# RWKV time and channel mixing, then cross-attention and layer normalisation

A Trainium2 kernel in raw Bass, and a series of changes to it. Each change is traced through the code, then its result is given.

The batch of 32 is handled as `G` = 4 groups of `GB` = 8 rows, and SP, Pool, ACT, DVE and PE each run their own instruction stream over those groups. `part_one(a, c, f)` works on up to three groups at once: projections and mixes for `a`, gating, channel mixing and query/key/value for `c`, and the final residual and norm for `f`. `part_two(r, a)` then interleaves 16 recurrence steps of group `r` (`spread`, `recur`, `read_state`, `gather`) with 16 attention steps of group `a` (`scores`, `maxima`, `less_max`, `exps`, `turn_probs`, `probs`, `values`, `averages`). SBUF and PSUM buffers are fixed and reused in one to four slots. All ordering between engines comes from explicit semaphores, most with thresholds that count up by group and step.

## The inputs

The reference program's inputs, by name, type and shape:

~~~text
x: float32 [32, 64, 256]
ctx_2048: float32 [32, 64, 256]
mask_Bx1xSxS2_ff0: float32 [32, 1, 64, 64]
L0_xattn_ln1_w: float32 [256]
L0_xattn_ln1_b: float32 [256]
L0_xattn_ln2_w: float32 [256]
L0_xattn_ln2_b: float32 [256]
L0_xattn_maa_x: float32 [256]
L0_xattn_maa_w1: float32 [256, 160]
L0_xattn_maa_w2: float32 [5, 32, 256]
L0_xattn_maa_stack: float32 [1, 5, 256]
L0_xattn_time_decay: float32 [256]
L0_xattn_td_w1: float32 [256, 64]
L0_xattn_td_w2: float32 [64, 256]
L0_xattn_u: float32 [32, 8, 1]
L0_xattn_Wr: float32 [256, 256]
L0_xattn_Wk: float32 [256, 256]
L0_xattn_Wv: float32 [256, 256]
L0_xattn_Wg: float32 [256, 256]
L0_xattn_Wo: float32 [256, 256]
L0_xattn_gn_w: float32 [256]
L0_xattn_gn_b: float32 [256]
L0_xattn_ffn_maa_k: float32 [256]
L0_xattn_ffn_maa_r: float32 [256]
L0_xattn_Wfk: float32 [256, 256]
L0_xattn_Wfr: float32 [256, 256]
L0_xattn_Wfv: float32 [256, 256]
L1_xattn_Wq: float32 [256, 256]
L1_xattn_bq: float32 [256]
L1_xattn_Wk: float32 [256, 64]
L1_xattn_bk: float32 [64]
L1_xattn_Wv: float32 [256, 64]
L1_xattn_bv: float32 [64]
L1_xattn_Wo: float32 [256, 256]
L1_xattn_bo: float32 [256]
L1_xattn_gamma: float32 [256]
L1_xattn_beta: float32 [256]
~~~

## The kernel

This version passes the check below. Parts that the changes do not touch are left out, as marked.

~~~python
import concourse.bass as bass
from concourse import mybir
from contextlib import ExitStack
B, L, E, H, S = 32, 64, 256, 32, 8
P = 128
GB = 8
G = B // GB
T = GB * L
NT = T // P
DM, DD = 32, 64
KVH, GR = 8, 4
NST = 16
WEIGHTS = [("w1", 5 * DM), ("td1", DD), ("Wv", E), ("Wk", E), ("Wr", E), ("Wg", E), ("Wo", E), ("Wfk", E),
           ("Wfr", E), ("Wfv", E), ("Q", E), ("K", E), ("V", KVH * S), ("O", E)]
W_AT, W_ALL = {}, 0
for _n, _w in WEIGHTS:
    W_AT[_n] = (W_ALL, _w)
    W_ALL += _w
W_FIRST = W_AT["Wo"][0]
VECS = ["ln1_w", "ln1_b", "ln2_w", "ln2_b", "maa_x", "st0", "st1", "st2", "st3", "st4", "decay", "u",
        "gn_w", "gn_b", "fk", "fr", "bq", "bk"]
VI = {n: i for i, n in enumerate(VECS)}
C_ID, C_R, C_S, C_SUM, C_CEN, NCONST = 0, 1, 9, 17, 18, 19
C_AVG = NCONST * P
C_SPR = C_AVG + H // 2
C_ALL = C_SPR + 2 * P
M_G, M_K, M_X, NMASK = 0, 4, 8, 10
NSET = 8
NROW = 3 * E + KVH * S
def xattn_kernel(nc, x, ctxT, srows, s0_in, mask, wpack, w2a, w2b, td2, vecs, consts, masks, rows, out):
    f32 = mybir.dt.float32
    ALU = mybir.AluOpType
    ACT = mybir.ActivationFunctionType
    AX = mybir.AxisListType
    MUL, ADD, SUB, MAX = ALU.mult, ALU.add, ALU.subtract, ALU.max
    es = ExitStack()
    with es:
        def sb(name, shape):
            return es.enter_context(nc.sbuf_tensor(name, shape, f32))
        Wt = sb("Wt", [P, 2, W_ALL])
        w2at = sb("w2at", [P, E])
        w2bt = sb("w2bt", [DM, E])
        td2t = sb("td2t", [DD, E])
        vt = sb("vt", [P, 2, len(VECS)])
        Ct = sb("Ct", [P, C_ALL])
        mk = sb("mk", [P, NMASK])
        rowt = sb("rowt", [P, NROW])
        qsc = sb("qsc", [P, GR])
        qbi = sb("qbi", [P, 2, GR])
        kbi = sb("kbi", [P, 2, 4])
        bvx = sb("bvx", [P, 2, 4, S])
        gnh = sb("gnh", [P, 2, 2])
        eps5 = sb("eps5", [P, 1])
        mhalf = sb("mhalf", [P, NT])
        marks = sb("marks", [P, 3])
        minus = sb("minus", [P, NT])
        epst = [sb(f"epst{k}", [P, NT]) for k in range(3)]
        xt = sb("xt", [P, NT, E])
        ct = sb("ct", [P, 2, GB, L])
        s0t = sb("s0t", [P, 2, GB, S])
        mt = sb("mt", [P, GB, L])
        stats = [sb(f"stats{k}", [P, NT, 6]) for k in range(3)]
        mv = [sb(f"mv{k}", [P, NT, 2]) for k in range(3)]
        rs = [sb(f"rs{k}", [P, 4, NT]) for k in range(3)]
        xn = sb("xn", [P, NT, E])
# ... lines 66 to 76 left out
        kT = sb("kT", [P, 2, GB, L])
        rT = sb("rT", [P, 2, GB, L])
        thg = sb("thg", [P, 2, T])
        g2 = sb("g2", [P, 2, T])
        uv = sb("uv", [P, 2, T])
        aS = sb("aS", [P, 2, GB, L])
        Sr = sb("Sr", [P, 3, GB, L])
        pr = sb("pr", [P, 2, GB, L])
        oc = sb("oc", [P, 2, T])
        sq = sb("sq", [P, 2, T])
        hid = sb("hid", [P, NT, E])
        vs = sb("vs", [P, NT, H])
        rg = sb("rg", [P, NT, H])
        meps = sb("meps", [P, NT, H])
        cb = sb("cb", [P, 2, GB, L])
        xc = sb("xc", [P, 2, GB, L + 1])
        qd = sb("qd", [P, 2, GB, GR, L])
        kd = sb("kd", [P, 2, GB, 4, L])
        Vd = sb("Vd", [P, GB, 4, 2, S + 1])
        nmx = sb("nmx", [P, 3, 8])
        ri2 = sb("ri2", [P, 2, 8])
        On = sb("On", [P, GB, 2, 8, S])
        x3 = sb("x3", [P, NT, E])
        zt = xmx
        ew = xmx
        sc, dx, ex, PTs = (xm[j] for j in range(4))
        bank = [es.enter_context(nc.psum_tensor(f"bank{i}", [P, 512], f32)) for i in range(8)]
        def b(i, kind=None):
            if kind == "time":
                return bank[i][:, :].rearrange("p (b l) -> p b l", l=L)
            if kind == "token":
                return bank[i][:, :].rearrange("p (t e) -> p t e", e=E)
            return bank[i][:, :]
        def W(n, kh, a=0, w=None):
            at, width = W_AT[n]
            return Wt[:, kh, at + a:at + a + (width if w is None else w)]
        def vec(n, h):
            return vt[:, h, VI[n]:VI[n] + 1]
        def C(i):
            return Ct[:, i * P:(i + 1) * P]
        def as_time(t):
            return t.rearrange("p (b l) -> p b l", l=L)
        def as_tokens(t):
            return t[:, :, :, :].rearrange("p h b l -> p (h b l)").rearrange("p (t e) -> p t e", e=E)
        def as_tok2(t):
            return t[:, :, :].rearrange("p h n -> p (h n)").rearrange("p (t e) -> p t e", e=E)
# ... lines 123 to 125 left out
        VR, SCB, PTB, OB, RO = (0, 1), (2, 3), (4, 5), 6, 7
        XXX = [(j, h) for h in range(2) for j in range(4)] + [(4, 0), (4, 1)]
        def sem(n):
            return es.enter_context(nc.semaphore(n))
# ... lines 130 to 136 left out
        q_mr = [sem(f"q_mr{k}") for k in range(3)]
        q_nm = [sem(f"q_nm{k}") for k in range(3)]
        a_xn = [sem(f"a_xn{k}") for k in range(3)]
        p_xT = [sem(f"p_xT{k}") for k in range(2)]
        a_xs = [sem(f"a_xs{k}") for k in range(2)]
        d_row = [sem(f"d_row{k}") for k in range(2)]
        d_sx = [sem(f"d_sx{k}") for k in range(2)]
        (d_xm0, p_h1, a_h1, p_xx, d_tj, q_xm, p_td1, a_hw, p_td2, a_ew, a_w, p_v, a_v, p_k, a_k, p_r, a_r,
         p_g, a_th, d_g2, d_z, p_us, d_uv) = map(sem, (
             "d_xm0 p_h1 a_h1 p_xx d_tj q_xm p_td1 a_hw p_td2 a_ew a_w p_v a_v p_k a_k p_r a_r "
             "p_g a_th d_g2 d_z p_us d_uv").split())
        (p_vr, d_s0, d_a, d_sc, q_pr, p_rd, p_o, a_oc, a_sq) = map(sem, "p_vr d_s0 d_a d_sc q_pr p_rd p_o a_oc a_sq".split())
        (p_var, a_vs, q_rg, p_rg, a_rg, p_sp, d_t1, d_t2, d_og, p_wo, d_x1, d_mixc, p_fk, a_rk, a_kk, p_fr, a_tr, p_fv, d_y1,
         d_hid, q_hb, p_hT, a_hT, ld_h, p_q, a_qd, p_K, d_kd, p_V, d_V) = map(sem, (
             "p_var a_vs q_rg p_rg a_rg p_sp d_t1 d_t2 d_og p_wo d_x1 d_mixc p_fk a_rk a_kk p_fr a_tr p_fv d_y1 "
             "d_hid q_hb p_hT a_hT ld_h p_q a_qd p_K d_kd p_V d_V").split())
        (p_s, d_ms, d_mx, q_dx, a_ex, p_pt, a_pt, p_av, d_ri2, d_on, p_ot, a_ot, p_w1, d_x3, q_fg, q_fb) = map(sem, (
            "p_s d_ms d_mx q_dx a_ex p_pt a_pt p_av d_ri2 d_on p_ot a_ot p_w1 d_x3 q_fg q_fb").split())
        block = es.enter_context(nc.Block())
        @block.sync
        def _(sp):
            def load_x(g):
                sp.dma_start(xt[:, :, :], x[bass.ds(g, 1), :, :, :].rearrange("a p t e -> (a p) t e")).then_inc(ld_x, 16)
            def load_c(g):
                sp.dma_start(ct[:, :, :, :], ctxT[bass.ds(g, 1), :, :, :, :].rearrange("a p h b l -> (a p) h b l")).then_inc(ld_c, 16)
            def load_s(g):
                sp.dma_start(s0t[:, :, :, :], s0_in[bass.ds(g, 1), :, :, :, :].rearrange("a p h b j -> (a p) h b j")).then_inc(ld_s, 16)
            def load_m(g):
                for h in range(2):
                    sp.dma_start(mt[h * L:(h + 1) * L, :, :],
                                 mask[bass.ds(g, 1), :, :, :].rearrange("a l b s -> (a l) b s")).then_inc(ld_m, 16)
            def store(g):
                sp.wait_ge(q_fb, g * NT + NT)
                sp.dma_start(out[bass.ds(g, 1), :, :, :].rearrange("a p t e -> (a p) t e"), x3[:, :, :]).then_inc(st_out, 16)
            def load_h(g):
                sp.dma_start(hid[:, :, :], x[bass.ds(g, 1), :, :, :].rearrange("a p t e -> (a p) t e")).then_inc(ld_h, 16)
# ... lines 173 to 211 left out
        def _(pool):
            eng = nc.gpsimd
            def rstd(k, g):
                pool.wait_ge(d_mv[k], g * NT + NT)
                if k < 2:
                    pool.wait_ge(a_xn[k], g * NT)
                eng.tensor_tensor(rs[k][:, 0, :], mv[k][:, :, 1], epst[k][:, :], ADD).then_inc(q_ve[k], 1)
                pool.wait_ge(q_ve[k], g + 1)
                eng.tensor_tensor(rs[k][:, 1, :], rs[k][:, 0, :], mhalf[:, :], ALU.pow).then_inc(q_rs[k], 1)
                pool.wait_ge(q_rs[k], g + 1)
                eng.tensor_tensor(rs[k][:, 2, :], rs[k][:, 1, :], mv[k][:, :, 0], MUL).then_inc(q_mr[k], 1)
                pool.wait_ge(q_mr[k], g + 1)
                eng.tensor_tensor(rs[k][:, 3, :], rs[k][:, 2, :], minus[:, :], MUL).then_inc(q_nm[k], 1)
            def add_mixes(g, first, end):
                for n in range(first, end):
                    j, h = XXX[n]
                    pool.wait_ge(d_tj, g * 10 + n + 1)
                    if n == 0:
                        pool.wait_ge(p_g, g * 2)
                    eng.tensor_tensor(xm[j][:, h, :, :], tj[:, n % 2, :, :], xs[:, h, :, 1:L + 1], ADD).then_inc(q_xm, 1)
            def head_rstd(g):
                pool.wait_ge(a_vs, g + 1)
                eng.tensor_tensor(rg[:, :, :], vs[:, :, :], meps[:, :, :], ALU.pow).then_inc(q_rg, 1)
            def read_state(g, t):
                pool.wait_ge(d_sc, g * NST + t + 1)
                if t == 0:
                    pool.wait_ge(a_r, g * 2 + 2)
                    pool.wait_ge(p_rd, g * NST)
                if t >= 2:
                    pool.wait_ge(p_rd, g * NST + t - 1)
                eng.tensor_tensor(pr[:, t % 2, :, :], Sr[:, t % 3, :, :], rT[:, t // 8, :, :], MUL).then_inc(q_pr, 1)
            def less_max(g, t):
                pool.wait_ge(d_mx, g * NST + t + 1)
                if t >= 2:
                    pool.wait_ge(a_ex, g * NST + t - 1)
                eng.tensor_tensor(dx[:, t % 2, :, :], sc[:, t % 2, :, :],
                                  nmx[:, t % 3, :].unsqueeze(2).to_broadcast([P, 8, L]), ADD).then_inc(q_dx, 1)
            def residual(g):
                pool.wait_ge(d_hid, g * 2 + 2)
                pool.wait_ge(p_hT, g * 2 + 2)
                eng.tensor_tensor(hid[:, :, :], hid[:, :, :], rowt[:, 0:E].unsqueeze(1).to_broadcast([P, NT, E]), ADD).then_inc(q_hb, 1)
            def finish(g):
                for t in range(NT):
                    pool.wait_ge(a_xn[2], g * NT + t + 1)
                    eng.tensor_tensor(x3[:, t, :], x3[:, t, :], rowt[:, E:2 * E], MUL).then_inc(q_fg, 1)
                    pool.wait_ge(q_fg, g * NT + t + 1)
                    eng.tensor_tensor(x3[:, t, :], x3[:, t, :], rowt[:, 2 * E:3 * E], ADD).then_inc(q_fb, 1)
            def part_one(a, c, f):
                if a is not None:
                    rstd(0, a)
                if c is not None:
                    head_rstd(c)
                if f is not None:
                    rstd(2, f)
                if a is not None:
                    add_mixes(a, 0, 6)
                if c is not None:
                    rstd(1, c)
                if a is not None:
                    add_mixes(a, 6, 10)
                if f is not None:
                    finish(f)
                if c is not None:
                    residual(c)
            def part_two(r, a):
                for t in range(NST):
                    if r is not None:
                        read_state(r, t)
                    if a is not None:
                        less_max(a, t)
            pool.wait_ge(d_const, NSET)
            pool.wait_ge(ld_v, 64)
            part_one(0, None, None)
            part_two(0, None)
# ... lines 286 to 295 left out
        def _(act):
# ... lines 297 to 302 left out
            def norm(k, g, dst, src):
                act.wait_ge(q_nm[k], g + 1)
                for t in range(NT):
                    eng.activation(dst[:, t, :], src[:, t, :], ACT.Identity, bias=rs[k][:, 3, t:t + 1],
                                   scale=rs[k][:, 1, t:t + 1]).then_inc(a_xn[k], 1)
            def affine(k, g, dst, banks):
                for h in range(2):
                    act.wait_ge(p_xT[k], g * 2 + h + 1)
                    eng.activation(dst[:, h, :, 1:L + 1], b(banks[h], "time"), ACT.Identity, bias=vec(f"ln{k + 1}_b", h),
                                   scale=vec(f"ln{k + 1}_w", h)).then_inc(a_xs[k], 1)
            def copies(g, made, sig, banks, dst):
                for h in range(2):
                    act.wait_ge(made, g * 2 + h + 1)
                    eng.activation(dst[:, h, :, :], b(banks[h], "time"), ACT.Copy).then_inc(sig, 1)
            def half_out(g, h):
                act.wait_ge(p_o, g * 2 + h + 1)
                if h == 0:
                    act.wait_ge(p_fv, g * 2)
                eng.activation(oc[:, h, :], b(RO), ACT.Copy).then_inc(a_oc, 1)
                eng.activation(sq[:, h, :], b(RO), ACT.Square).then_inc(a_sq, 1)
            def exps(g, t):
                act.wait_ge(q_dx, g * NST + t + 1)
                if t >= 2:
                    act.wait_ge(p_pt, g * NST + t - 1)
                eng.activation(ex[:, t % 2, :, :], dx[:, t % 2, :, :], ACT.Exp).then_inc(a_ex, 1)
            def probs(g, t):
                act.wait_ge(p_pt, g * NST + t + 1)
                if t >= 2:
                    act.wait_ge(p_av, g * NST + t - 1)
                eng.activation(PTs[:, t % 2, :, :], b(PTB[t % 2], "time"), ACT.Copy).then_inc(a_pt, 1)
            def turned(f):
                for c in range(2):
                    act.wait_ge(p_ot, f * 2 + c + 1)
                    eng.activation(cb[:, :, 4 * c:4 * c + 4, :],
                                   bank[OTB[c]][:, :].rearrange("p (b g l) -> p g b l", b=4, g=2), ACT.Copy).then_inc(a_ot, 1)
            def part_one(a, c, f):
                if c is not None:
                    half_out(c, 1)
                if f is not None:
                    act.wait_ge(p_q, (f + 1) * 2)
                    turned(f)
                if a is not None:
                    act.wait_ge(ld_x, a * 16 + 16)
                    act.wait_ge(p_xT[0], a * 2)
                    norm(0, a, xn, xt)
                if c is not None:
                    act.wait_ge(p_var, c + 1)
                    act.wait_ge(q_rg, c)
                    eng.activation(vs[:, :, :], bank[VAR][:, 0:NT * H].rearrange("p (t k) -> p t k", k=H), ACT.Identity,
                                   bias=eps5[:, :]).then_inc(a_vs, 1)
                if a is not None:
                    act.wait_ge(d_xm0, a * 2)
                    act.wait_ge(q_xm, a * 10)
                    affine(0, a, xs, XA)
                if c is not None:
                    act.wait_ge(p_rg, c + 1)
                    if f is not None:
                        act.wait_ge(p_w1, f * 2 + 2)
                    eng.activation(cb[0:H, 0, :, :], bank[RGB][0:H, :].rearrange("p (b l) -> p b l", l=L), ACT.Copy).then_inc(a_rg, 1)
                if a is not None:
                    act.wait_ge(p_h1, a * 2 + 1)
                    act.wait_ge(p_td2, a * 2)
                    eng.activation(h1a[:, :], b(H1[0]), ACT.Tanh).then_inc(a_h1, 1)
                    act.wait_ge(p_h1, a * 2 + 2)
                    eng.activation(h1b[:, :], bank[H1[1]][0:DM, :], ACT.Tanh).then_inc(a_h1, 1)
                if f is not None:
                    norm(2, f, x3, x3)
                if c is not None:
                    act.wait_ge(d_og, c * 2 + 2)
                    norm(1, c, as_tok2(oc), hid)
                if a is not None:
                    act.wait_ge(p_td1, a + 1)
                    act.wait_ge(p_xx, a * 10 + 8)
                    eng.activation(hw, bank[TD1][0:DD, :], ACT.Tanh).then_inc(a_hw, 1)
                    act.wait_ge(d_sc, a * NST)
                    for h in range(2):
                        act.wait_ge(p_td2, a * 2 + h + 1)
                        eng.activation(ew[:, h, :, :], b(TD2[h], "time"), ACT.Exp, bias=vec("decay", h)).then_inc(a_ew, 1)
                        act.wait_ge(a_ew, a * 2 + h + 1)
                        eng.activation(wS[:, h, :, 1:L], ew[:, h, :, 0:L - 1], ACT.Exp, scale=-1.0).then_inc(a_w, 1)
# ... lines 383 to 388 left out
                if c is not None:
                    act.wait_ge(d_mixc, c * 4 + 4)
                    for h in range(2):
                        act.wait_ge(p_fk, c * 2 + h + 1)
                        eng.activation(cb[:, h, :, :], b(FKB[h], "time"), ACT.Relu).then_inc(a_rk, 1)
                        act.wait_ge(a_rk, c * 2 + h + 1)
                        eng.activation(cb[:, h, :, :], cb[:, h, :, :], ACT.Square).then_inc(a_kk, 1)
                if a is not None:
                    act.wait_ge(d_a, a * NST)
                    act.wait_ge(d_z, a * 2)
                    copies(a, p_k, a_k, KB, kT)
                if c is not None:
                    for i in range(2):
                        act.wait_ge(p_fr, c * 2 + i + 1)
                        eng.activation(oc[:, i, :], b(FRB[i]), ACT.Tanh, scale=0.5).then_inc(a_tr, 1)
                if a is not None:
                    act.wait_ge(q_pr, a * NST)
# ... lines 406 to 410 left out
                if c is not None:
                    act.wait_ge(p_fv, c * 2 + 2)
                    for h in range(2):
                        act.wait_ge(p_hT, c * 2 + h + 1)
                        eng.activation(cb[:, h, :, :], b(HTB[h], "time"), ACT.Copy).then_inc(a_hT, 1)
                    act.wait_ge(p_s, c * NST)
                    for h in range(2):
                        act.wait_ge(p_q, c * 2 + h + 1)
                        for i in range(GR):
                            eng.activation(qd[:, h, :, i, :], b(QB[h], "time"), ACT.Identity, bias=qbi[:, h, i:i + 1],
                                           scale=qsc[:, i:i + 1]).then_inc(a_qd, 1)
            def part_two(r, a):
                for t in range(NST):
                    if a is not None:
                        if t >= 1:
                            probs(a, t - 1)
                        exps(a, t)
                    if r is not None and t == 9:
                        half_out(r, 0)
                if a is not None:
                    probs(a, NST - 1)
            act.wait_ge(d_const, NSET)
            act.wait_ge(d_set, 10)
            part_one(0, None, None)
            part_two(0, None)
            part_one(1, 0, None)
            part_two(1, 0)
            with act.Fori(2, G) as g:
                part_one(g, g - 1, g - 2)
                part_two(g, g - 1)
            part_one(None, G - 1, G - 2)
            part_two(None, G - 1)
            act.wait_ge(p_q, G * 2)
# ... lines 444 to 446 left out
        def _(dve):
            eng = nc.vector
            def moments(k, g, src, ready=None):
                for t in range(NT):
                    if ready is not None and t % 2 == 0:
                        dve.wait_ge(ready, g * 2 + t // 2 + 1)
                    eng.bn_stats(stats[k][:, t, :], src[:, t, :]).then_inc(d_bn[k], 1)
                dve.wait_ge(d_bn[k], g * NT + NT)
                if k < 2:
                    dve.wait_ge(q_nm[k], g)
                eng.tensor_copy(marks[:, k:k + 1], stats[k][:, NT - 1, 0:1])
                for t in range(NT):
                    eng.bn_aggr(mv[k][:, t, :], stats[k][:, t, :]).then_inc(d_mv[k], 1)
# ... lines 460 to 465 left out
            def mix(k, g, h, dst, shifted, src, name, sig):
                dve.wait_ge(d_sx[k], g * 2 + h + 1)
                eng.scalar_tensor_tensor(dst, shifted[:, h, :, :], vec(name, h), src[:, h, :, 1:L + 1], MUL, ADD).then_inc(sig, 1)
            def scaled_shifts(g, first, end):
                for n in range(first, end):
                    j, h = XXX[n]
                    dve.wait_ge(p_xx, g * 10 + n + 1)
                    if n >= 2:
                        dve.wait_ge(q_xm, g * 10 + n - 1)
                    eng.scalar_tensor_tensor(tj[:, n % 2, :, :], b(n % 4, "time"), vec(f"st{j}", h), sx[:, h, :, :],
                                             ADD, MUL).then_inc(d_tj, 1)
            def recur(g, t):
                h, j = divmod(t, 8)
                n = g * NST + t
                eng.tensor_copy(aS[:, t % 2, :, 0], s0t[:, h, :, j]).then_inc(d_s0, 1)
                dve.wait_ge(p_vr, n + 1)
                eng.tensor_tensor(aS[:, t % 2, :, 1:L], b(t % 2, "time")[:, :, 0:L - 1], kT[:, h, :, 0:L - 1], MUL).then_inc(d_a, 1)
                if t == 0:
                    dve.wait_ge(a_w, g * 2 + 2)
                    dve.wait_ge(q_pr, g * NST)
                if t >= 3:
                    dve.wait_ge(q_pr, n - 2)
                dve.wait_ge(d_a, n + 1)
                dve.wait_ge(d_s0, n + 1)
                fl = "p b l -> p (b l)"
                eng.tensor_tensor_scan(Sr[:, t % 3, :, :].rearrange(fl), wS[:, h, :, :].rearrange(fl),
                                       aS[:, t % 2, :, :].rearrange(fl), 0.0, MUL, ADD).then_inc(d_sc, 1)
            def maxima(g, t):
                n = g * NST + t
                dve.wait_ge(p_s, n + 1)
                if t == 0:
                    dve.wait_ge(ld_m, g * 32 + 32)
                if t >= 2:
                    dve.wait_ge(q_dx, n - 1)
                eng.tensor_tensor(sc[:, t % 2, :, :], b(SCB[t % 2], "time"),
                                  mt[:, t // 2, :].unsqueeze(1).to_broadcast([P, 8, L]), ADD).then_inc(d_ms, 1)
                dve.wait_ge(d_ms, n + 1)
                if t >= 3:
                    dve.wait_ge(q_dx, n - 2)
                eng.tensor_reduce(nmx[:, t % 3, :], sc[:, t % 2, :, :], AX.X, MAX, negate=True).then_inc(d_mx, 1)
            def averages(g, t):
                n = g * NST + t
                dve.wait_ge(p_av, n + 1)
                o = bank[OB][:, 0:8 * (S + 1)].rearrange("p (k d) -> p k d", d=S + 1)
                eng.reciprocal(ri2[:, t % 2, :], o[:, :, S]).then_inc(d_ri2, 1)
                dve.wait_ge(d_ri2, n + 1)
                eng.tensor_tensor(On[:, t // 2, t % 2, :, :], o[:, :, 0:S],
                                  ri2[:, t % 2, :].unsqueeze(2).to_broadcast([P, 8, S]), MUL).then_inc(d_on, 1)
            def finish(g):
                dve.wait_ge(ld_c, min_c(g))
                for c in range(2):
                    dve.wait_ge(p_w1, g * 2 + c + 1)
                    dve.wait_ge(q_hb, g + 1)
                    eng.tensor_tensor(x3[:, 2 * c:2 * c + 2, :], b(W1B[c], "token"), hid[:, 2 * c:2 * c + 2, :], ADD).then_inc(d_x3, 1)
                moments(2, g, x3, d_x3)
            def min_c(g):
                return G * 16 if isinstance(g, int) else (g + 2) * 16
            def part_one(a, c, f):
                if a is not None:
                    dve.wait_ge(ld_x, a * 16 + 16)
                    moments(0, a, xt)
                    shifts(0, a, sx, xs, 1)
                    dve.wait_ge(p_us, a * 2)
                    dve.wait_ge(a_w, a * 2)
                    for h in range(2):
                        mix(0, a, h, xmx[:, h, :, :], sx, xs, "maa_x", d_xm0)
                if f is not None:
                    finish(f)
                if c is not None:
                    dve.wait_ge(p_s, c * NST)
                    for h in range(2):
                        dve.wait_ge(p_K, c * 2 + h + 1)
                        for i in range(4):
                            eng.tensor_scalar(kd[:, h, :, i, :], b(KEY[h], "time"), mk[:, M_K + i:M_K + i + 1], kbi[:, h, i:i + 1],
                                              MUL, ADD).then_inc(d_kd, 1)
                    for h in range(2):
                        dve.wait_ge(p_sp, c * 2 + h + 1)
                        dve.wait_ge(a_oc, c * 2 + h + 1)
                        eng.tensor_tensor(oc[:, h, :], oc[:, h, :], b(SPR[h]), MUL).then_inc(d_t1, 1)
                        dve.wait_ge(d_t1, c * 2 + h + 1)
                        eng.tensor_scalar(oc[:, h, :], oc[:, h, :], gnh[:, h, 0:1], gnh[:, h, 1:2], MUL, ADD).then_inc(d_t2, 1)
                        dve.wait_ge(d_t2, c * 2 + h + 1)
                        eng.tensor_tensor(sq[:, h, :], g2[:, h, :], oc[:, h, :], MUL).then_inc(d_og, 1)
                    dve.wait_ge(p_V, c + 1)
                    for i in range(2):
                        eng.scalar_tensor_tensor(
                            Vd[:, :, :, i, 0:S], b(VAL).rearrange("p (b k x d) -> p b k x d", b=GB, k=4, x=2)[:, :, :, i, :],
                            mk[:, M_X + i:M_X + i + 1], bvx[:, i, :, :].unsqueeze(1).to_broadcast([P, GB, 4, S]),
                            MUL, ADD).then_inc(d_V, 1)
                if a is not None:
                    scaled_shifts(a, 0, 6)
                if c is not None:
                    dve.wait_ge(ld_h, c * 16 + 16)
                    for i in range(2):
                        dve.wait_ge(p_wo, c * 2 + i + 1)
                        eng.tensor_tensor(hid[:, 2 * i:2 * i + 2, :], b(WOB[i], "token"), hid[:, 2 * i:2 * i + 2, :], ADD).then_inc(d_x1, 1)
                    moments(1, c, hid, d_x1)
                if a is not None:
# ... lines 564 to 576 left out
                if c is not None:
                    for i in range(2):
                        dve.wait_ge(a_tr, c * 2 + i + 1)
                        dve.wait_ge(p_fv, c * 2 + i + 1)
                        eng.scalar_tensor_tensor(sq[:, i, :], oc[:, i, :], 1.0, b(FVB[i]), ADD, MUL).then_inc(d_y1, 1)
                        dve.wait_ge(d_y1, c * 2 + i + 1)
                        dve.wait_ge(a_xn[1], c * NT + 2 * i + 2)
                        eng.scalar_tensor_tensor(hid[:, 2 * i:2 * i + 2, :], sq[:, i, :].rearrange("p (t e) -> p t e", e=E), 0.5,
                                                 hid[:, 2 * i:2 * i + 2, :], MUL, ADD).then_inc(d_hid, 1)
                if a is not None:
                    for h in range(2):
                        dve.wait_ge(a_th, a * 2 + h + 1)
                        eng.scalar_tensor_tensor(g2[:, h, :], thg[:, h, :], 1.0, b(GTB[h]), ADD, MUL).then_inc(d_g2, 1)
                    for h in range(2):
                        dve.wait_ge(p_us, a * 2 + h + 1)
                        dve.wait_ge(a_v, a * 2 + h + 1)
                        dve.wait_ge(p_o, a * 2)
                        eng.tensor_tensor(uv[:, h, :], b(UB[h]), vT[:, h, :, :].rearrange("p b l -> p (b l)"), MUL).then_inc(d_uv, 1)
                    dve.wait_ge(ld_s, a * 16 + 16)
            def part_two(r, a):
                for t in range(NST):
                    if r is not None:
                        recur(r, t)
                    if a is not None:
                        maxima(a, t)
                        if t >= 3:
                            averages(a, t - 3)
                if a is not None:
                    for t in range(NST - 3, NST):
                        averages(a, t)
            eng.memset(wS[:, :, :, 0], 0.0).then_inc(d_const, 1)
            eng.memset(eps5[:, :], 1e-5).then_inc(d_const, 1)
            eng.memset(mhalf[:, :], -0.5).then_inc(d_const, 1)
            eng.memset(meps[:, :, :], -0.5).then_inc(d_const, 1)
            eng.memset(minus[:, :], -1.0).then_inc(d_const, 1)
            for k in range(3):
                eng.memset(epst[k][:, :], (1e-5, 1e-5, 1e-6)[k]).then_inc(d_const, 1)
            dve.wait_ge(ld_v, 64)
            eng.tensor_scalar(qsc[:, :], mk[:, M_G:M_G + 4], float(S) ** -0.5, None, MUL).then_inc(d_set, 1)
            dve.wait_ge(d_set, 1)
            for h in range(2):
                eng.tensor_scalar(qbi[:, h, :], qsc[:, :], vec("bq", h), None, MUL).then_inc(d_set, 1)
                eng.tensor_scalar(kbi[:, h, :], mk[:, M_K:M_K + 4], vec("bk", h), None, MUL).then_inc(d_set, 1)
                bv = rowt[:, 3 * E:NROW].rearrange("p (k x d) -> p k x d", k=4, x=2)
                eng.tensor_scalar(bvx[:, h, :, :], bv[:, :, h, :], mk[:, M_X + h:M_X + h + 1], None, MUL).then_inc(d_set, 1)
            eng.tensor_scalar(gnh[:, :, :], vt[:, :, VI["gn_w"]:VI["gn_w"] + 2], 0.5, None, MUL).then_inc(d_set, 1)
# ... lines 623 to 637 left out
        def _(pe):
            mm = nc.tensor.matmul
            def turn(k, g, src, banks, sig):
                for h in range(2):
                    for t in range(NT):
                        i = nc.tensor.transpose(bank[banks[h]][:, t * P:(t + 1) * P], src[:, t, h * P:(h + 1) * P], C(C_ID))
                    i.then_inc(sig, 1)
            def channels(o, lhs, rhs, sig, m=None):
                for kh in range(2):
                    i = mm(o, lhs(kh), rhs(kh), start=(kh == 0), stop=(kh == 1))
                i.then_inc(sig, 1)
            def full(o, name, src, h, sig):
                channels(b(o, "time"), lambda kh: W(name, kh, h * P, P), lambda kh: src[:, kh, :, :], sig)
            def tokens(o, lhs, name, sig):
                for t in range(2):
                    for kh in range(2):
                        i = mm(b(o, "token")[:, t, :], lhs(t, kh), W(name, kh), start=(kh == 0), stop=(kh == 1))
                i.then_inc(sig, 1)
# ... lines 656 to 663 left out
            def spread(g, t):
                if t == 0:
                    pe.wait_ge(d_g2, g * 2 + 2)
                elif t == 1:
                    pe.wait_ge(d_uv, g * 2 + 1)
                else:
                    pe.wait_ge(d_a, g * NST + t - 1)
                mm(b(t % 2, "time"), C(C_R + t % 8), vT[:, t // 8, :, :], start=True, stop=True).then_inc(p_vr, 1)
            def gather(g, t):
                h, j = divmod(t, 8)
                if j == 0:
                    pe.wait_ge(d_uv, g * 2 + h + 1)
                    if h == 0:
                        pe.wait_ge(a_hT, g * 2)
                    else:
                        pe.wait_ge(a_sq, g * 2 + 1)
                    mm(b(RO), C(C_CEN), uv[:, h, :], start=True, stop=False)
                pe.wait_ge(q_pr, g * NST + t + 1)
                i = mm(b(RO, "time"), C(C_S + j), pr[:, t % 2, :, :], start=False, stop=(j == 7))
                i.then_inc(p_rd, 1)
                if j == 7:
                    pe.wait_ge(p_rd, g * NST + t + 1)
                    pe.nop().then_inc(p_o, 1)
            def scores(g, t, r):
                bb, h = divmod(t, 2)
                if t == 0:
                    if r is not None:
                        pe.wait_ge(d_uv, r * 2 + 2)
                        pe.wait_ge(d_g2, r * 2 + 2)
                    pe.wait_ge(a_qd, g * 8 + 8)
                    pe.wait_ge(d_kd, g * 8 + 8)
                if t >= 2:
                    pe.wait_ge(d_ms, g * NST + t - 1)
                for i in range(2):
                    m = mm(bank[SCB[t % 2]][:, 256 * i:256 * i + 256], qd[:, h, bb, 2 * i:2 * i + 2, :].rearrange("p g l -> p (g l)"),
                           kd[:, h, bb, :, :].rearrange("p k s -> p (k s)"), start=True, stop=True)
                m.then_inc(p_s, 1)
            def turn_probs(g, t):
                pe.wait_ge(a_ex, g * NST + t + 1)
                if t >= 2:
                    pe.wait_ge(a_pt, g * NST + t - 1)
                for i in range(4):
                    m = nc.tensor.transpose(bank[PTB[t % 2]][:, i * P:(i + 1) * P],
                                            ex[:, t % 2, 2 * i:2 * i + 2, :].rearrange("p k s -> p (k s)"), C(C_ID))
                m.then_inc(p_pt, 1)
            def values(g, t):
                bb, h = divmod(t, 2)
                pe.wait_ge(a_pt, g * NST + t + 1)
                if t == 0:
                    pe.wait_ge(d_V, g * 2 + 2)
                if t >= 1:
                    pe.wait_ge(d_on, g * NST + t)
                for i in range(4):
                    m = mm(bank[OB][:, 18 * i:18 * i + 18], PTs[:, t % 2, 2 * i:2 * i + 2, :].rearrange("p k s -> p (k s)"),
                           Vd[:, bb, 2 * h + i % 2, :, :].rearrange("p x d -> p (x d)"), start=True, stop=True)
                m.then_inc(p_av, 1)
# ... lines 720 to 727 left out
            def project_output(g):
                for c in range(2):
                    pe.wait_ge(a_ot, g * 2 + c + 1)
                    tokens(W1B[c], lambda t, gp: cb[:, gp, 4 * c + 2 * t:4 * c + 2 * t + 2, :].rearrange("p b l -> p (b l)"), "O", p_w1)
            def tok(src, c):
                return lambda t, kh: src[:, kh, (2 * c + t) * P:(2 * c + t + 1) * P]
            def part_one(a, c, f):
                if f is not None:
                    turn_output(f)
                if c is not None:
                    pe.wait_ge(a_sq, c * 2 + 2)
                    for t in range(NT):
                        for h in range(2):
                            at = t * H + h * H // 2
                            i = mm(bank[VAR][:, at:at + H // 2], sq[:, h, t * P:(t + 1) * P], Ct[:, C_AVG:C_AVG + H // 2],
                                   start=True, stop=True)
                    i.then_inc(p_var, 1)
                if f is not None:
                    project_output(f)
                if a is not None:
                    pe.wait_ge(a_xn[0], a * NT + NT)
                    pe.wait_ge(d_a, a * NST)
                    turn(0, a, xn, XA, p_xT[0])
                if c is not None:
                    pe.wait_ge(ld_w2, 16)
                    pe.wait_ge(ld_c, c * 16 + 16)
                    if f is not None:
                        pe.wait_ge(d_x3, f * 2 + 1)
                        pe.wait_ge(a_ot, f * 2 + 2)
                    for h in range(2):
                        channels(b(KEY[h], "time"), lambda kh: W("K", kh, h * P, P), lambda kh: ct[:, kh, :, :], p_K)
                    pe.wait_ge(q_rg, c + 1)
                    pe.wait_ge(a_vs, c + 1)
                    for t in range(NT):
                        i = nc.tensor.transpose(bank[RGB][0:H, t * P:(t + 1) * P], rg[:, t, :], C(C_ID))
                    i.then_inc(p_rg, 1)
                if a is not None:
                    pe.wait_ge(d_xm0, a * 2 + 2)
                    if c is not None and f is not None:
                        pe.wait_ge(d_ms, a * NST - NST)
                    channels(b(H1[0], "time"), lambda kh: W("w1", kh, 0, P), lambda kh: xmx[:, kh, :, :], p_h1)
                    channels(as_time(bank[H1[1]][0:DM, :]), lambda kh: W("w1", kh, P, DM), lambda kh: xmx[:, kh, :, :], p_h1)
                if c is not None:
                    pe.wait_ge(a_rg, c + 1)
                    if f is not None:
                        pe.wait_ge(d_x3, f * 2 + 2)
                    for h in range(2):
                        mm(b(SPR[h], "time"), Ct[0:H, C_SPR + h * P:C_SPR + (h + 1) * P], cb[0:H, 0, :, :],
                           start=True, stop=True).then_inc(p_sp, 1)
                    pe.wait_ge(d_kd, c * 8 + 4)
                    for bb in range(GB):
# ... lines 779 to 787 left out
                if c is not None:
                    pe.wait_ge(d_og, c * 2 + 2)
                    pe.wait_ge(d_kd, c * 8 + 8)
                    for i in range(2):
# ... lines 792 to 809 left out
                if c is not None:
                    pe.wait_ge(d_mixc, c * 4 + 2)
                    pe.wait_ge(d_x1, c * 2 + 2)
                    for h in range(2):
                        channels(b(FKB[h]), lambda kh: W("Wfk", kh, h * P, P), lambda kh: oc[:, kh, :], p_fk)
# ... lines 815 to 818 left out
                if c is not None:
                    pe.wait_ge(d_mixc, c * 4 + 4)
                    pe.wait_ge(a_xs[1], c * 2 + 2)
                    for i in range(2):
# ... lines 823 to 828 left out
                if c is not None:
                    pe.wait_ge(a_kk, c * 2 + 2)
                    for i in range(2):
                        tokens(FVB[i], tok(cb[:, :, :, :].rearrange("p h b l -> p h (b l)"), i), "Wfv", p_fv)
# ... lines 833 to 837 left out
                if c is not None:
                    pe.wait_ge(d_hid, c * 2 + 2)
                    pe.wait_ge(a_tr, c * 2 + 2)
                    turn(1, c, hid, HTB, p_hT)
                if a is not None:
                    pe.wait_ge(a_r, a * 2 + 2)
                    for h in range(2):
                        pe.wait_ge(d_z, a * 2 + h + 1)
                        mm(b(UB[h], "time"), C(C_SUM), zt[:, h, :, :], start=True, stop=True).then_inc(p_us, 1)
                if c is not None:
                    pe.wait_ge(a_hT, c * 2 + 2)
                    for h in range(2):
                        channels(b(QB[h], "time"), lambda kh: W("Q", kh, h * P, P), lambda kh: cb[:, kh, :, :], p_q)
            def part_two(r, a):
                for t in range(NST + 2):
                    if t < NST:
                        if r is not None:
                            spread(r, t)
                        if a is not None:
                            scores(a, t, r)
                    if a is not None and 1 <= t <= NST:
                        turn_probs(a, t - 1)
                    if t >= 2:
                        if r is not None:
                            gather(r, t - 2)
                        if a is not None:
                            values(a, t - 2)
            pe.wait_ge(ld_cn, 16)
            pe.wait_ge(ld_w, 64)
            part_one(0, None, None)
            part_two(0, None)
            part_one(1, 0, None)
            part_two(1, 0)
            with pe.Fori(2, G) as g:
                part_one(g, g - 1, g - 2)
                part_two(g, g - 1)
            part_one(None, G - 1, G - 2)
            part_two(None, G - 1)
            turn_output(G - 1)
# ... lines 877 to 900 left out
def kernel(**inputs):
# ... lines 902 to 908 left out
    def halves(w):
        return w.reshape(2, P, -1).transpose(1, 0, 2)
# ... lines 911 to 940 left out
    args = [nc.dram_tensor(k, t.shape, my.dt.from_np(t.dtype), kind="ExternalInput").ap() for k, t in arrays.items()]
    out = nc.dram_tensor("out", (G, P, NT, E), my.dt.from_np(np.dtype("float32")), kind="ExternalOutput").ap()
# ... lines 943 to 946 left out
~~~

## The check

Each version is built for the chip and then run in the instruction-level simulator with its race detector on. The run must end, and the outputs must be finite and agree with the reference within bounds. A version can fail by a data race (a PSUM bank conflict among them), a semaphore race, a deadlock, NaN or inf, wrong values, a read of memory that it has not written, or a refusal by the build. The simulator fills memory that was never written with NaN and refuses most reads of bytes that still belong to an earlier tile.

## Change 1, to the kernel above

~~~diff
--- before.py
+++ after.py
@@ -25,7 +25,7 @@
 C_SPR = C_AVG + H // 2
 C_ALL = C_SPR + 2 * P
 M_G, M_K, M_X, NMASK = 0, 4, 8, 10
-NSET = 8
+NSET = 6
 NROW = 3 * E + KVH * S
 def xattn_kernel(nc, x, ctxT, srows, s0_in, mask, wpack, w2a, w2b, td2, vecs, consts, masks, rows, out):
     f32 = mybir.dt.float32
@@ -50,7 +50,6 @@
         kbi = sb("kbi", [P, 2, 4])
         bvx = sb("bvx", [P, 2, 4, S])
         gnh = sb("gnh", [P, 2, 2])
-        eps5 = sb("eps5", [P, 1])
         mhalf = sb("mhalf", [P, NT])
         marks = sb("marks", [P, 3])
         minus = sb("minus", [P, NT])
@@ -86,8 +85,8 @@
         sq = sb("sq", [P, 2, T])
         hid = sb("hid", [P, NT, E])
         vs = sb("vs", [P, NT, H])
+        vi = sb("vi", [P, NT, H])
         rg = sb("rg", [P, NT, H])
-        meps = sb("meps", [P, NT, H])
         cb = sb("cb", [P, 2, GB, L])
         xc = sb("xc", [P, 2, GB, L + 1])
         qd = sb("qd", [P, 2, GB, GR, L])
@@ -146,9 +145,9 @@
              "d_xm0 p_h1 a_h1 p_xx d_tj q_xm p_td1 a_hw p_td2 a_ew a_w p_v a_v p_k a_k p_r a_r "
              "p_g a_th d_g2 d_z p_us d_uv").split())
         (p_vr, d_s0, d_a, d_sc, q_pr, p_rd, p_o, a_oc, a_sq) = map(sem, "p_vr d_s0 d_a d_sc q_pr p_rd p_o a_oc a_sq".split())
-        (p_var, a_vs, q_rg, p_rg, a_rg, p_sp, d_t1, d_t2, d_og, p_wo, d_x1, d_mixc, p_fk, a_rk, a_kk, p_fr, a_tr, p_fv, d_y1,
+        (p_var, d_vs, d_vi, a_sd, p_rg, a_rg, p_sp, d_t1, d_t2, d_og, p_wo, d_x1, d_mixc, p_fk, a_rk, a_kk, p_fr, a_tr, p_fv, d_y1,
          d_hid, q_hb, p_hT, a_hT, ld_h, p_q, a_qd, p_K, d_kd, p_V, d_V) = map(sem, (
-             "p_var a_vs q_rg p_rg a_rg p_sp d_t1 d_t2 d_og p_wo d_x1 d_mixc p_fk a_rk a_kk p_fr a_tr p_fv d_y1 "
+             "p_var d_vs d_vi a_sd p_rg a_rg p_sp d_t1 d_t2 d_og p_wo d_x1 d_mixc p_fk a_rk a_kk p_fr a_tr p_fv d_y1 "
              "d_hid q_hb p_hT a_hT ld_h p_q a_qd p_K d_kd p_V d_V").split())
         (p_s, d_ms, d_mx, q_dx, a_ex, p_pt, a_pt, p_av, d_ri2, d_on, p_ot, a_ot, p_w1, d_x3, q_fg, q_fb) = map(sem, (
             "p_s d_ms d_mx q_dx a_ex p_pt a_pt p_av d_ri2 d_on p_ot a_ot p_w1 d_x3 q_fg q_fb").split())
@@ -229,9 +228,6 @@
                     if n == 0:
                         pool.wait_ge(p_g, g * 2)
                     eng.tensor_tensor(xm[j][:, h, :, :], tj[:, n % 2, :, :], xs[:, h, :, 1:L + 1], ADD).then_inc(q_xm, 1)
-            def head_rstd(g):
-                pool.wait_ge(a_vs, g + 1)
-                eng.tensor_tensor(rg[:, :, :], vs[:, :, :], meps[:, :, :], ALU.pow).then_inc(q_rg, 1)
             def read_state(g, t):
                 pool.wait_ge(d_sc, g * NST + t + 1)
                 if t == 0:
@@ -259,8 +255,6 @@
             def part_one(a, c, f):
                 if a is not None:
                     rstd(0, a)
-                if c is not None:
-                    head_rstd(c)
                 if f is not None:
                     rstd(2, f)
                 if a is not None:
@@ -346,10 +340,9 @@
                     act.wait_ge(p_xT[0], a * 2)
                     norm(0, a, xn, xt)
                 if c is not None:
-                    act.wait_ge(p_var, c + 1)
-                    act.wait_ge(q_rg, c)
-                    eng.activation(vs[:, :, :], bank[VAR][:, 0:NT * H].rearrange("p (t k) -> p t k", k=H), ACT.Identity,
-                                   bias=eps5[:, :]).then_inc(a_vs, 1)
+                    act.wait_ge(d_vi, c + 1)
+                    act.wait_ge(p_rg, c)
+                    eng.activation(rg[:, :, :], vi[:, :, :], ACT.Sqrt).then_inc(a_sd, 1)
                 if a is not None:
                     act.wait_ge(d_xm0, a * 2)
                     act.wait_ge(q_xm, a * 10)
@@ -422,13 +415,14 @@
             def part_two(r, a):
                 for t in range(NST):
                     if a is not None:
-                        if t >= 1:
-                            probs(a, t - 1)
+                        if t >= 2:
+                            probs(a, t - 2)
                         exps(a, t)
                     if r is not None and t == 9:
                         half_out(r, 0)
                 if a is not None:
-                    probs(a, NST - 1)
+                    for t in range(NST - 2, NST):
+                        probs(a, t)
             act.wait_ge(d_const, NSET)
             act.wait_ge(d_set, 10)
             part_one(0, None, None)
@@ -521,6 +515,12 @@
             def min_c(g):
                 return G * 16 if isinstance(g, int) else (g + 2) * 16
             def part_one(a, c, f):
+                if c is not None:
+                    dve.wait_ge(p_var, c + 1)
+                    eng.tensor_scalar(vs[:, :, :], bank[VAR][:, 0:NT * H].rearrange("p (t k) -> p t k", k=H), 1e-5, None, ADD).then_inc(d_vs, 1)
+                    dve.wait_ge(d_vs, c + 1)
+                    dve.wait_ge(a_sd, c)
+                    eng.reciprocal(vi[:, :, :], vs[:, :, :]).then_inc(d_vi, 1)
                 if a is not None:
                     dve.wait_ge(ld_x, a * 16 + 16)
                     moments(0, a, xt)
@@ -595,19 +595,17 @@
                     dve.wait_ge(ld_s, a * 16 + 16)
             def part_two(r, a):
                 for t in range(NST):
+                    if a is not None and t >= 4:
+                        averages(a, t - 4)
                     if r is not None:
                         recur(r, t)
                     if a is not None:
                         maxima(a, t)
-                        if t >= 3:
-                            averages(a, t - 3)
-                if a is not None:
-                    for t in range(NST - 3, NST):
+                if a is not None:
+                    for t in range(NST - 4, NST):
                         averages(a, t)
             eng.memset(wS[:, :, :, 0], 0.0).then_inc(d_const, 1)
-            eng.memset(eps5[:, :], 1e-5).then_inc(d_const, 1)
             eng.memset(mhalf[:, :], -0.5).then_inc(d_const, 1)
-            eng.memset(meps[:, :, :], -0.5).then_inc(d_const, 1)
             eng.memset(minus[:, :], -1.0).then_inc(d_const, 1)
             for k in range(3):
                 eng.memset(epst[k][:, :], (1e-5, 1e-5, 1e-6)[k]).then_inc(d_const, 1)
@@ -756,8 +754,7 @@
                         pe.wait_ge(a_ot, f * 2 + 2)
                     for h in range(2):
                         channels(b(KEY[h], "time"), lambda kh: W("K", kh, h * P, P), lambda kh: ct[:, kh, :, :], p_K)
-                    pe.wait_ge(q_rg, c + 1)
-                    pe.wait_ge(a_vs, c + 1)
+                    pe.wait_ge(a_sd, c + 1)
                     for t in range(NT):
                         i = nc.tensor.transpose(bank[RGB][0:H, t * P:(t + 1) * P], rg[:, t, :], C(C_ID))
                     i.then_inc(p_rg, 1)
~~~

The change moves the head normalisation from Pool's pow to DVE `reciprocal` plus ACT Sqrt, drops `eps5` and `meps`, lowers `NSET`, and runs `probs` one step later and moves `averages` from the end of a step to the head of the next. Two things are to be checked: whether DVE's new `p_var` wait heading `part_one` depends on nothing DVE issues later, and whether `values`' `d_on` and `a_pt` waits stay satisfiable with the moved `averages` and the delayed `probs`.

`p_var` is raised by PE behind `pe.wait_ge(a_sq, c * 2 + 2)`. ACT gives that count in `half_out(c, 1)`, the first work of its `part_one`, behind `p_o >= c * 2 + 2`. That signal follows `gather(c, 15)`, which waits for Pool's `q_pr`, itself fed by `d_sc` of `recur(c, 15)`. This `recur` stands in the `part_two` that DVE has already issued. The third new wait, `a_sd >= c`, is the preceding group's Sqrt. By the printed lines, DVE therefore waits on its own past only. The six remaining memsets meet `NSET = 6`.

Within a group, PE reaches `values(a, s)` in step s + 2, up to s = 13 behind `spread` and `scores` of s + 2. Its `a_pt` comes from `probs(a, s)`, which opens ACT's step s + 2 (for the last two s it stands in ACT's tail) and needs `turn_probs(a, s)` from PE's step s + 1. Its `d_on` comes from `averages(a, s - 1)`, heading DVE's step s + 3 or, from s = 13 on, in DVE's tail. DVE first finishes `recur` and `maxima` up to s + 2, both fed by PE work queued ahead of `values(a, s)`. The `p_av` that `averages(a, s - 1)` needs is one PE step old. Twelve calls plus a tail of four keep `d_on` at 16 per group.

Verdict: it passes the check.

Result: the version passed the check.

## Change 2, to the kernel above

~~~diff
--- before.py
+++ after.py
@@ -595,6 +595,8 @@
                     dve.wait_ge(ld_s, a * 16 + 16)
             def part_two(r, a):
                 for t in range(NST):
+                    if a is not None and t >= 4:
+                        averages(a, t - 4)
                     if r is not None:
                         recur(r, t)
                     if a is not None:
~~~

The change adds a call `averages(a, t - 4)` for `t >= 4` at the head of each step of DVE's `part_two`, ahead of `recur`, and leaves the other `averages` calls in place. Two things are to be checked: whether `bank[OB]` holds the step that each `averages` call names when it reads, and whether `d_ri2` and `d_on` advance by exactly `NST` per group.

`averages(a, s)` reads `bank[OB]`, one bank shared by all steps, after `p_av >= n + 1`. PE's `values(a, 1)` rewrites its 72 columns once `d_on` shows one step done. With `a` = 0, DVE's step 3 ends with `averages(0, 0)` and step 4 now opens with `averages(0, 0)` again. The first call's `d_on` already frees the bank for `values(0, 1)`, and `p_av >= 1` is long satisfied, so the bank need not hold step 0.

The kept calls number 13 in the loop and 3 in the tail, which is `NST`. The new line adds 12, for `t` = 4 to 15, so `d_ri2` and `d_on` advance by 28 per group.

The break comes at the first instruction of the repeat. Its `eng.reciprocal(ri2[:, t % 2, :], o[:, :, S])` writes slot 0 of `ri2`, which the multiply of the first call reads. That multiply signals `d_on`, but the reciprocal waits only for `p_av >= 1`, raised before the multiply. No wait orders the write after that read: a data race. The repeat's useless `d_ri2 >= 1` guards an instruction behind it.

Verdict: it fails with a data race.

Result: the version failed with a data race.

~~~text
RaceCondition: Single-core race (core 0)
WRITE(ri2) without proper synchronization with prior op READ(ri2) which is DVE instruction #186, but this WRITE is only synchronized with DVE instructions through #185.
Prior Instruction I-1865 : DVE TensorTensor wait:S[d_ri2]>=1 out=[dt.float32@On_set:[[1024, 128], [1, 64]]] in=[dt.float32@bank6_set:[[512, 128], [9, 8], [1, 8]], dt.float32@ri2_set:[[16, 128], [1, 8], [0, 8]]] op=AluOpType.mult  update:S[d_on]++1
Current Instruction I-1867 : DVE Reciprocal wait:S[p_av]>=1 out=[dt.float32@ri2_set:[[16, 128], [1, 8]]] in=[dt.float32@bank6_set+8:[[512, 128], [9, 8]]]  update:S[d_ri2]++1
~~~

## Change 3, to the kernel above

~~~diff
--- before.py
+++ after.py
@@ -25,7 +25,7 @@
 C_SPR = C_AVG + H // 2
 C_ALL = C_SPR + 2 * P
 M_G, M_K, M_X, NMASK = 0, 4, 8, 10
-NSET = 8
+NSET = 6
 NROW = 3 * E + KVH * S
 def xattn_kernel(nc, x, ctxT, srows, s0_in, mask, wpack, w2a, w2b, td2, vecs, consts, masks, rows, out):
     f32 = mybir.dt.float32
~~~

The change lowers `NSET`, the count of `d_const` that Pool and ACT wait for before their first `part_one`, from 8 to 6. Two things are to be checked: whether the memsets of `epst[1]` and `epst[2]` are ordered before the `rstd` calls that read them, through `d_mv` or another wait, and whether the first six memsets cover every constant not ordered by a later wait.

DVE's stream opens with eight memsets in the order `wS`, `eps5`, `mhalf`, `meps`, `minus`, `epst[0]`, `epst[1]`, `epst[2]`. A wait for 6 leaves the last two uncovered. Their only printed reader is Pool's `rstd(k, g)`, which starts with `pool.wait_ge(d_mv[k], g * NT + NT)` ahead of the read of `epst[k]`. For `k` = 1 and 2, `d_mv[k]` is raised by `bn_aggr` in DVE's `moments`, called from `part_one`, so every such increment stands behind all eight memsets in DVE's program. The Trainium skill's PSUM page calls VectorE's queue strict FIFO. The first four counts of `d_mv[1]` or `d_mv[2]` therefore order the memset before the read.

The first six cover the rest. ACT's bias `eps5` is second; Pool's `mhalf`, `meps` and `minus` are third to fifth; `epst[0]`, read by `rstd(0, 0)`, is sixth. `wS[:, :, :, 0]` is first. With eight increments available, a threshold of 6 is also reached.

Verdict: it passes the check.

Result: the version passed the check.
